# A change to a kernel

A Trainium2 kernel in raw Bass. Each change is traced through the code before it is run; then its result is given, and at the end why.

## The inputs

From the reference program:

~~~python
kernel_name = 'mk_conv_preact_d4_conv_nchw16_r4_758e38'
~~~

The reference program's inputs, by name, type and shape:

~~~text
x: float32 [8, 16, 128, 128]
L0_conv_weights: float32 [16, 16, 3, 3]
L0_conv_biases: float32 [16]
L2_conv_weight: float32 [16, 16, 3, 3]
L3_conv_K: float32 [3, 3, 16, 16]
~~~

## The kernel

This version passes the check below. Parts that the changes do not touch are left out, as marked.

~~~python
import concourse.bass as bass
import numpy as np
from concourse import mybir
from contextlib import ExitStack
B, C, H, W = 8, 16, 128, 128
G = 8
GC = C // G
EPS = 1e-5
TAPS = 3
WIN = 8
OUT_ROWS = WIN - TAPS + 1
NBLK = -(-H // OUT_ROWS)
# ... lines 13 to 15 left out
SPLIT_G = [(0, 4), (4, 4), (8, 4), (12, 4), (16, 4), (20, 2)]
NG = len(SPLIT_G)
WN = TAPS * OP
NMAT = 4
ROUNDS = C // (2 * NMAT)
NCHK = C // NMAT
POWERS = 4
APPLIED = 4
# ... lines 24 to 27 left out
K_HOT = K_TAP + TAPS * OUT_ROWS
# ... lines 29 to 33 left out
def shape_constants():
    c = np.zeros((128, K_ALL), np.float32)
    q = np.arange(128)
    row, ch = q // C, q % C
# ... lines 38 to 49 left out
            res[r * C + k, 1, r - 1, k] = 1.0
    c[:, K_RES:K_RES + WN] = res.reshape(128, WN)
# ... lines 52 to 58 stand in the diff
    c[:, K_EDGE + 1] = row != WIN - 1
    c[:, K_EDGE + 2] = row == 0
    c[:, K_EDGE + 3] = row == WIN - 1
    return c
def at(per, b, n=0):
    return b * per + n
def wait(eng, sem, value):
    if isinstance(value, int) and value <= 0:
        return
    eng.wait_ge(sem, value)
def build(nc, x, w0, b0, w2, w3, consts, y, rows_dram):
    f32, f32r = mybir.dt.float32, mybir.dt.float32r
    ALU, ACT, AX = mybir.AluOpType, mybir.ActivationFunctionType, mybir.AxisListType
    ctx = ExitStack()
    with ctx:
        def sb(name, shape, dt=f32):
            return ctx.enter_context(nc.sbuf_tensor(name, shape, dt))
        def pb(name, shape):
            return ctx.enter_context(nc.psum_tensor(name, shape, f32))
        def sem(name):
            return ctx.enter_context(nc.semaphore(name))
# ... lines 80 to 85 left out
        onehot = cst[:, K_HOT:K_HOT + G]
        edge_keep = cst[:, K_EDGE:K_EDGE + 2]
        edge_drop = cst[:, K_EDGE + 2:K_EDGE + 4]
        ones_mean = sb("ones_mean", [128, 128])
        ones_var = sb("ones_var", [128, 128])
# ... lines 91 to 133 left out
        cA, cC = Conv("A", w0), Conv("C", w2)
        cD = Conv("D", w3, cA.d)
        cA1 = Lodger("A1", cA, cC)
        s_pad = sem("pad_C_ready")
        bias = sb("bias", [OP, 1])
        x1 = sb("x1", [H, C, W])
        x2 = sb("x2", [H, C, W])
# ... lines 141 to 146 stand in the diff
        tC = sb("tC", [128, 6, G])
        pick = sb("pick", [128, 2, G])
        RX, RY, RY2, RZ, RZ2, RC, VT = ([sb(f"{n}{s}", [128, NMAT, 128]) for s in range(2)]
# ... lines 150 to 156 left out
        scl = sb("scl", [128, 4, C])
        conv_ps = [pb(f"conv_ps{i}", [128, 4, W]) for i in range(2)]
        R_ps = [pb(f"R_ps{s}", [128, NMAT, 128]) for s in range(2)]
        V_ps = [pb(f"V_ps{s}", [128, NMAT, 128]) for s in range(2)]
        win_ps = pb("win_ps", [128, 512])
# ... lines 162 to 167 stand in the diff
        sC_bn, sC_sum, sC_ve, sC_sd = (sem(f"rows_C_{n}") for n in ("stat", "sum", "var", "sqrt"))
        s_chainB = sem("chain_B")
# ... lines 170 to 181 left out
        s_Rp = sem("R_product")
        s_Vp = sem("V_product")
        s_R = sem("R_ready")
        s_V = sem("V_ready")
        s_U = sem("U_ready")
        s_half = sem("y_plus_y2_ready")
        s_E = sem("z_plus_z2_ready")
        s_C3 = sem("y_y2_z_ready")
# ... lines 190 to 197 left out
        s_tail = [sem(f"last_win_D{p}_loaded") for p in range(3)]
# ... lines 199 to 201 left out
        def windows_of(groups):
            return sum(SPLIT_G[g][1] for g in groups)
# ... lines 204 to 210 stand in the diff
            second = isinstance(b, int) and b == 1
            win = (cA1 if second else cA).win
            by_sp, by_pool = (s_xsp1, s_xpool1) if second else (s_xsp, cA.s_win)
            if second:
                eng.wait_ge(s_zero, 2)
            else:
                wait(eng, cA.s_dl, at(NG, b - 1, g + 1))
            k0, kn = SPLIT_G[g]
# ... lines 219 to 224 left out
        def store_x1(sp, b):
# ... lines 226 to 228 left out
            for g, (k0, kn) in enumerate(SPLIT_G):
                sp.wait_ge(cA.s_out, at(NG, b, g + 1))
                regular = min(kn, NBLK - 1 - k0)
# ... lines 232 to 238 left out
        def load_x1(sp, b):
            wait(sp, s_keep, at(1, b))
            wait(sp, s_U, at(NCHK, b - 1, 2))
            sp.wait_ge(s_x1d, at(16 * n_x1d, b, 16 * n_x1d))
            for c0 in (0, C // 2):
# ... lines 244 to 250 stand in the diff
        def store_x2_edges(sp, b):
            sp.wait_ge(s_x2, at(NCHK, b, NCHK))
            sp.dma_start(rows_dram[0:1, :, :], x2[H - 1:H, :, :]).then_inc(s_xs, 16)
            sp.dma_start(rows_dram[H + 1:H + 2, :, :], x2[0:1, :, :]).then_inc(s_xs, 16)
        def load_x2(sp, b, g):
            if g == 0:
                wait(sp, cC.s_dl, at(NG, b))
                if isinstance(b, int) and b == 0:
                    sp.wait_ge(cA.s_dl, 2 * NG)
                sp.wait_ge(s_xs, at(16 * n_xs, b, 16 * n_xs))
            k0, kn = SPLIT_G[g]
            regular = min(kn, NBLK - 1 - k0)
# ... lines 263 to 269 stand in the diff
            sp.wait_ge(cC.s_out, at(NG, b, NG))
            wait(sp, cD.s_dl, at(NG, b))
            o, w, last = cC.out, cD.win, NBLK - 1
            above = window_row(last) - OUT_ROWS * (last - 1)
            below = OUT_ROWS * last - (LAST_ROW + 1)
            sp.dma_start(w[C:C + OP, :, :], o[:, :, :]).then_inc(cD.s_win, 16)
            sp.dma_start(w[0:C, 1:last, :], o[OP - C:OP, 0:last - 1, :]).then_inc(cD.s_win, 16)
            sp.dma_start(w[0:C, last, :], o[above * C:(above + 1) * C, last - 1, :]).then_inc(cD.s_win, 16)
            sp.dma_start(w[(WIN - 1) * C:, 0:last - 1, :], o[0:C, 1:last, :]).then_inc(cD.s_win, 16)
# ... lines 279 to 282 left out
        def windows_from_windows_last(sp):
            o, w, last = cC.out, cD.win, NBLK - 1
# ... lines 285 to 297 left out
        def store_y(sp, b, groups=range(NG), done=None):
# ... lines 299 to 301 left out
            wait(sp, s_ycol, at(1, b, 1))
            if 0 in groups:
                sp.dma_start(rows(H - 1, H), cC.out[OP - C:OP, NBLK - 1, :]).then_inc(s_yrow, 16)
            for g in groups:
                k0, kn = SPLIT_G[g]
                wait(sp, cD.s_out, at(NG, b, g + 1))
                for k in reversed(range(k0, k0 + kn)):
                    if k < NBLK - 1:
                        sp.dma_start(rows(OUT_ROWS * k, OUT_ROWS * (k + 1)), cD.out[:, k, :]).then_inc(done, 16)
# ... lines 311 to 322 stand in the diff
            def __call__(self, ins):
                self.n += 1
                ins.then_inc(self.s, 1)
                self.eng.wait_ge(self.s, at(self.per, self.b, self.n))
# ... lines 327 to 333 stand in the diff
        def shares(dve, link, c, b, main, last):
            rows, j = (OP, 2) if is_tail(c, b) else (128, 0)
            link(dve.tensor_tensor(col(c, PART, rows=rows), last, share[0:rows, j + 1:j + 2], ALU.mult))
            dve.scalar_tensor_tensor(col(c, SUM, rows=rows), main, share[0:rows, j:j + 1],
                                     col(c, PART, rows=rows), ALU.mult, ALU.add).then_inc(c.s_stat, 1)
        def win_stats_1(dve, c, b, *parts):
            n, last = (n_x3 if c is cD else n_x), NBLK // 3
            tail = is_tail(c, b)
            rows, src = (OP, cC.out) if tail else (128, c.win)
            for part in parts:
                turn = b if c is cD or (isinstance(b, int) and b == 0) else b - 1
                if c is cA1 and part < 2:
                    dve.wait_ge(*((s_xsp1, 16 * n_xs_sp), (s_xpool1, 16 * n))[part])
                elif c is cA and part == 0:
# ... lines 348 to 354 stand in the diff
                if part == 2:
                    link = Chain(dve, c.s_chain, NWIN, b)
                    link(dve.bn_stats(c.bn[0:rows, last, :], src[:, NBLK - 1, :]))
# ... lines 358 to 363 stand in the diff
            link = Chain(dve, c.s_chain, NWIN, b, NWIN_1)
            rows = OP if is_tail(c, b) else 128
            dve.wait_ge(c.s_sum, at(2, b, 1))
# ... lines 367 to 384 left out
            if is_tail(c, b):
                dve.wait_ge(s_first, 1)
                dve.memset(col(c, SPARE), 0.0).then_inc(c.s_fix, 1)
# ... lines 388 to 390 left out
        def last_window(dve, c):
            return dve.tensor_scalar(c.win[:, NBLK - 1, :], c.win[:, NBLK - 1, :], edge_keep[:, 1:2],
                                     col(c, ADD + 1), ALU.mult, ALU.add)
        def win_stats_3(dve, c, b):
            link = Chain(dve, c.s_chain, NWIN, b, NWIN_1 + NWIN_2)
# ... lines 396 to 402 stand in the diff
            if c is not cA1:
                wait(dve, c.s_acc, at(NG, b))
            if c is cC and isinstance(b, int) and b == 0:
# ... lines 406 to 410 left out
        def low_parts(dve, c, b, g):
            k0, kn = SPLIT_G[g]
            dve.wait_ge(c.s_dh, at(NG, b, g + 1))
            dve.scalar_tensor_tensor(c.d[:, 1, k0:k0 + kn, 1:W + 1], c.win[:, k0:k0 + kn, :], col(c, MEAN),
                                     c.d[:, 0, k0:k0 + kn, 1:W + 1].bitcast(f32),
                                     ALU.subtract, ALU.subtract).then_inc(c.s_dl, 1)
        def high_parts(act, c, b, g):
            k0, kn = SPLIT_G[g]
# ... lines 419 to 429 left out
            if g == 0:
                act.wait_ge(c.s_fix, at(1, b, 1))
                if c is not cA1:
                    wait(act, c.s_acc, at(NG, b))
                if c is cC and isinstance(b, int) and b == 0:
# ... lines 435 to 442 stand in the diff
            rows = OP if is_tail(c, b) else 128
            pe.wait_ge(c.s_stat, at(2, b, 1))
            pe.matmul(win_ps[:, 0:1], same_group[0:rows, :], col(c, SUM, rows=rows), start=True, stop=True)\
                .then_inc(c.s_sum, 1)
        def win_var(pe, c, b):
            rows = OP if is_tail(c, b) else 128
# ... lines 449 to 488 stand in the diff
            if g == 0:
                pe.wait_ge(c.s_w, at(1, b, 1))
            pe.wait_ge(c.s_dl, at(NG, b, g + 1))
            if c is cC:
                pe.wait_ge(s_pad, at(NG, b, g + 1))
            if beside and g < 2:
                pe.wait_ge(s_V0, at(NCHK, b + 1, 2 + g + 1))
            elif g >= 2:
                pe.wait_ge(c.s_out, at(NG, b, g - 1))
            elif prev is not None:
                pe.wait_ge(prev[0].s_out, at(NG, prev[1], NG - 1 + g))
            n = 0
            for dx in range(TAPS):
                for wp, dp in ((0, 0), (0, 1), (1, 0)):
                    ins = pe.matmul(conv_ps[g % 2][0:OP, 0:kn, :], c.w[:, wp, dx * OP:(dx + 1) * OP],
                                    c.d[:, dp, k0:k0 + kn, dx:dx + W], start=n == 0, stop=n == 8)
                    n += 1
            ins.then_inc(c.s_acc, 1)
        def conv_out(act, c, b, g):
            k0, kn = SPLIT_G[g]
# ... lines 509 to 535 left out
        per_R = NCHK * POWERS
# ... lines 537 to 539 left out
        def n_R(r, k, s):
            return 2 * POWERS * r + 2 * k + s + 1
# ... lines 542 to 571 left out
        def pe_norms(pe, b, prev, nxt):
            wait(pe, s_x2, at(NCHK, b))
            for ch in range(NCHK):
                if ch == NCHK - 1:
                    pe_gram(pe, b, 0)
                pe.wait_ge(s_DN, at(NCHK, b, ch + 1))
# ... lines 578 to 583 left out
                    ins = pe.transpose(T_ps[ch][:, m, :], DN[:, NMAT * ch + m, :], ident)
# ... lines 585 to 594 stand in the diff
                    pe.wait_ge(s_abs, at(1, b, 1))
                    pe.transpose(row_ps[0:2 * C, 128:256], sums[:, :, :].rearrange("p a c -> p (a c)"), ident)\
# ... lines 597 to 601 left out
        def products(pe, out, lhsT, rhs, done):
            for m in range(NMAT):
                ins = pe.matmul(out[:, m, :], lhsT[:, m, :], rhs[:, m, :], start=True, stop=True)
            ins.then_inc(done, 1)
        def pe_square(pe, b, r):
# ... lines 607 to 616 stand in the diff
                pe.wait_ge(s_R, at(per_R, b, n_R(r, k - 1, s)))
                products(pe, R_ps[s], (RY, RY, RZ)[k - 1][s], (RY, RY2, RZ)[k - 1][s], s_Rp)
        def pe_apply(pe, b, r, j):
            for s in range(2):
                ch = 2 * r + s
                if j == 1:
                    pe.wait_ge(s_R, at(per_R, b, n_R(r, POWERS - 1, s)))
                else:
                    pe.wait_ge((s_E, s_C3)[j - 2], at(NCHK, b, ch + 1))
                pe.wait_ge(s_V, at(per_V, b, n_V(r, j - 1, s)))
                products(pe, V_ps[s], (RZ2, RX, RC)[j - 1][s], V[ch] if j == 1 else VT[s], s_Vp)
# ... lines 628 to 635 stand in the diff
                    pe_gram(pe, i, j + 1)
# ... lines 637 to 670 stand in the diff
                conv_group(pe, cC, i, g, (cD, i - 1))
            win_mean(pe, cD, i)
# ... lines 673 to 675 left out
        def act_sqrt(act, s_ve, s_sd, out, in_, b):
            act.wait_ge(s_ve, at(1, b, 1))
            act.activation(out, in_, ACT.Sqrt).then_inc(s_sd, 1)
        def act_norms(act, b, prev, nxt):
# ... lines 680 to 695 stand in the diff
        def act_U(act, b, ch):
# ... lines 697 to 701 left out
        def act_DN(act, b, ch):
            if ch == 0:
                act.wait_ge(sB_bn, at(2, b, 2))
                wait(act, s_Gr, at(NCHK, b))
            for g in range(ch * NMAT // GC, (ch + 1) * NMAT // GC):
                ins = act.activation(DN[:, GC * g:GC * (g + 1), :], x1[:, GC * g:GC * (g + 1), :], ACT.Identity,
                                     bias=tB[:, 0, g:g + 1], scale=-1.0)
            ins.then_inc(s_DN, 1)
        def win_sqrt(act, c, b):
            act_sqrt(act, c.s_ve, c.s_sd, col(c, SD), col(c, VE), b)
        def keep_x1(act, b):
            wait(act, s_xs, at(16 * n_xs, b))
            c1 = NMAT * NCHK // 2
            act.activation(x2[:, c1:C, :], x1[:, c1:C, :], ACT.Copy).then_inc(s_keep, 1)
        def act_cycle(act, i, prev, nxt, nxt2):
            act_norms(act, i, prev, nxt)
            for k in range(POWERS):
                act_step(act, i, 0, k, 0)
                if k == 0:
                    act_U(act, i, 0)
# ... lines 722 to 761 stand in the diff
                high_parts(act, cC, i, g)
            for g in range(NG):
                conv_out(act, cC, i, g)
            win_sqrt(act, cD, i)
            for g in range(NG):
# ... lines 767 to 775 stand in the diff
                dve.wait_ge(s_DN, at(NCHK, b, ch + 1))
                dve.tensor_reduce(sums[:, 0, NMAT * ch:NMAT * (ch + 1)], DN[:, NMAT * ch:NMAT * (ch + 1), :],
# ... lines 778 to 808 stand in the diff
            if ch >= 2:
                dve.wait_ge(s_Vp, at(per_Vp, b, n_Vp(0, 2, s)))
            for m in range(NMAT):
                ins = dve.scalar_tensor_tensor(RX[s][:, m, :], R_ps[s][:, m, :],
                                               scl[:, 1, NMAT * ch + m:NMAT * ch + m + 1], ident,
                                               ALU.mult, ALU.subtract)
            ins.then_inc(s_R0, 1)
        def dve_step(dve, b, r, j, s):
            ch = 2 * r + s
            dve.wait_ge(s_Vp, at(per_Vp, b, n_Vp(r, j, s)))
            if j == 0:
                dve.wait_ge(s_V0s, at(NCHK, b, ch + 1))
                if ch == 0:
                    dve.wait_ge(s_sc, at(1, b, 1))
                for m in range(NMAT):
                    ins = dve.scalar_tensor_tensor(V[ch][:, m, :], V_ps[s][:, m, :],
                                                   scl[:, 2, NMAT * ch + m:NMAT * ch + m + 1],
                                                   U[ch][:, m, :], ALU.mult, ALU.add)
                ins.then_inc(s_V, 1)
            elif j < APPLIED - 1:
                dve.wait_ge(s_V, at(per_V, b, n_V(r, 0, s)))
                dve.tensor_tensor(VT[s][:, :, :], V_ps[s][:, :, :], V[ch][:, :, :], ALU.add).then_inc(s_V, 1)
            else:
                dve.wait_ge(s_U, at(NCHK, b, ch + 1))
                if ch == 0:
                    wait(dve, s_xs, at(16 * n_xs, b))
# ... lines 835 to 855 stand in the diff
            n = (cA, cC, cD).index(c) * (2 * TAPS - 1) + (2 * dy if dy else 1)
            dve.tensor_tensor(
                tmp if dy else base,
                c.compact[:, dy, :, :].unsqueeze(2).broadcast_to([128, TAPS, OUT_ROWS, C]),
                tap_mask[:, dy, :].unsqueeze(1).unsqueeze(3).broadcast_to([128, TAPS, OUT_ROWS, C]),
                ALU.mult).then_inc(s_toep, 1)
            dve.wait_ge(s_toep, n)
            if dy:
# ... lines 864 to 958 stand in the diff
            for g in range(NG):
# ... lines 960 to 965 left out
        def pool_pads(pool, b, *groups):
            for g in groups:
                k0, kn = SPLIT_G[g]
# ... lines 969 to 972 left out
        def pool_add(pool, b, ch):
# ... lines 974 to 976 left out
            kept = x1 if ch < 2 else x2
# ... lines 978 to 995 stand in the diff
            pool_powers(pool, i, 0)
# ... lines 997 to 1058 left out
        def _(act):
# ... lines 1060 to 1070 left out
            for g in range(3, NG):
                high_parts(act, cA1, 1, g)
# ... lines 1073 to 1092 stand in the diff
            for g in range(NG):
                low_parts(dve, cA1, 1, g)
        @block.vector
        def _(dve):
            for c in (cA, cA1, cD):
                dve.memset(c.win[:, 0, :], 0.0)
                dve.memset(c.win[:, NBLK - 1, :], 0.0).then_inc(s_zero, 1)
            dve.wait_ge(s_cst, 16)
            dve.wait_ge(s_wld, 16)
# ... lines 1102 to 1113 stand in the diff
        def _(pe):
            pe.wait_ge(s_cst, 16)
# ... lines 1116 to 1118 left out
            for g in range(NG):
                conv_group(pe, cA, 0, g, None)
                if g == 2:
                    win_mean(pe, cA1, 1)
                if g == 3:
# ... lines 1124 to 1132 stand in the diff
    import concourse.bacc as bacc
    from concourse.bass_utils import run_bass_kernel_spmd
# ... lines 1135 to 1152 left out
~~~

## The check

Each version is built for the chip and then run in the instruction-level simulator with its race detector on. The run must end, and the outputs must be finite and agree with the reference within bounds. A version can fail by a data race, a semaphore race, a deadlock, NaN or inf, wrong values, a read of memory that it has not written, or a refusal by the build. The simulator fills memory that was never written with NaN and refuses most reads of bytes that still belong to an earlier tile.

## Change 1, to the kernel above

~~~diff
--- before.py
+++ after.py
@@ -52,7 +52,7 @@
     tap = np.zeros((128, TAPS, OUT_ROWS), np.float32)
     for dy in range(TAPS):
         for r in range(OUT_ROWS):
-            tap[(row == r + dy), dy, r] = 1.0
+            tap[(row == r + dy), dy, r] = 2.0
     c[:, K_TAP:K_TAP + TAPS * OUT_ROWS] = tap.reshape(128, -1)
     c[q, K_HOT + ch // GC] = 1.0
     c[:, K_EDGE + 0] = row != 0
@@ -141,6 +141,7 @@
         DN = sb("DN", [H, C, W])
         st = sb("st", [128, G, 6])
         st_C = sb("st_C", [128, G, 6])
+        dev_C = sb("dev_C", [128, 2, G * 2])
         x1_dram = nc.dram_tensor("x1_dram", (H, C, W), f32, kind="Internal").ap()
         dev = sb("dev", [128, 2, G * 2])
         tB = sb("tB", [128, 6, G])
@@ -162,6 +163,7 @@
         row_ps = pb("row_ps", [128, 512])
         s_xsp = sem("x_loaded_by_sp")
         s_xsp1, s_xpool1 = sem("x_1_loaded_by_sp"), sem("x_1_loaded_by_pool")
+        s_first_C = [sem(f"win_C_group_{g}_loaded") for g in range(2)]
         s_x1d = sem("x1_rows_in_dram")
         s_x1 = sem("x1_rows_loaded")
         sB_bn, sB_sum, sB_ve, sB_sd = (sem(f"rows_B_{n}") for n in ("stat", "sum", "var", "sqrt"))
@@ -204,7 +206,7 @@
         n_xs_sp, n_x = windows_of(SP_X), windows_of(POOL_X)
         n_x1d, n_x1 = NG + 1, 2
         n_xs = NCHK + 2
-        n_x2 = NG + 1
+        n_x2 = NG - 1
         n_x3 = 5
         n_y = NBLK
         def load_x(eng, b, g):
@@ -244,7 +246,7 @@
                 sp.dma_start(x1[:, c0:c0 + C // 2, :], x1_dram[:, c0:c0 + C // 2, :]).then_inc(s_x1, 16)
         def store_x2(sp, b, ch):
             if ch == 0:
-                wait(sp, cC.s_win, at(16 * n_x2, b))
+                wait(sp, cC.s_dl, at(NG, b))
             sp.wait_ge(s_x2, at(NCHK, b, ch + 1))
             cs = slice(NMAT * ch, NMAT * (ch + 1))
             sp.dma_start(rows_dram[1:H + 1, cs, :], x2[:, cs, :]).then_inc(s_xs, 16)
@@ -263,7 +265,8 @@
             def windows(first_row, n):
                 return bass.AP(tensor=rows_dram.tensor, offset=rows_dram.offset + first_row * C * W,
                                ap=[[W, WIN * C], [OUT_ROWS * C * W, n], [1, W]])
-            sp.dma_start(cC.win[:, k0:k0 + regular, :], windows(OUT_ROWS * k0, regular)).then_inc(cC.s_win, 16)
+            sp.dma_start(cC.win[:, k0:k0 + regular, :], windows(OUT_ROWS * k0, regular))\
+                .then_inc(s_first_C[g] if g < 2 else cC.s_win, 16)
             if regular < kn:
                 sp.dma_start(cC.win[:, NBLK - 1:NBLK, :], windows(LAST_ROW + 1, 1)).then_inc(cC.s_win, 16)
         def windows_from_windows(sp, b):
@@ -311,12 +314,10 @@
                     else:
                         first = FULL - (LAST_ROW + 1)
                         sp.dma_start(rows(FULL, H - 1), cD.out[first * C:OP - C, k, :]).then_inc(done, 16)
-        def newton(dve, link, inv, ve, sd, t1, t2):
-            link(dve.reciprocal(t1, sd))
-            link(dve.tensor_tensor(t2, t1, t1, ALU.mult))
-            link(dve.tensor_tensor(t2, t2, ve, ALU.mult))
-            link(dve.tensor_scalar(t2, t2, -0.5, 1.5, ALU.mult, ALU.add))
-            link(dve.tensor_tensor(inv, t1, t2, ALU.mult))
+        def half_rsqrt(dve, link, inv, ve, sd, t):
+            link(dve.reciprocal(t, sd))
+            link(dve.scalar_tensor_tensor(t, ve, t, sd, ALU.mult, ALU.add))
+            link(dve.reciprocal(inv, t))
         class Chain:
             def __init__(self, eng, s, per, b, done=0):
                 self.eng, self.s, self.per, self.b, self.n = eng, s, per, b, done
@@ -327,7 +328,7 @@
         MEAN, NEG, VE, SD, T1, T2, INV, OUTB, DEV, ADD, SPARE, PART, SUM = 0, 1, 2, 3, 4, 5, 6, 7, 8, 10, 12, 13, 14
         def col(c, j, n=1, rows=128):
             return c.col[0:rows, j:j + n]
-        NWIN_1, NWIN_2, NWIN_3 = 3, 8, 5
+        NWIN_1, NWIN_2, NWIN_3 = 3, 8, 3
         NWIN = NWIN_1 + NWIN_2 + NWIN_3 + 2
         def is_tail(c, b):
             return c is cD and isinstance(b, int) and b == B - 1
@@ -348,7 +349,7 @@
                     dve.wait_ge(s_xsp, at(16 * n_xs_sp, turn, 16 * n_xs_sp))
                 elif not tail and c is not cA1 and part == (1 if c is cA else 0):
                     dve.wait_ge(c.s_win, at(16 * n, turn, 16 * n))
-                for j in (range(3), range(3, 6), range(6, last))[part]:
+                for j in (range(3), range(3, 6), range(6, last), ())[part]:
                     if tail:
                         dve.wait_ge(cC.s_out, at(NG, b, (3 * j + 2) // SPLIT_G[0][1] + 1))
                     dve.bn_stats(c.bn[0:rows, j, :], src[:, 3 * j:3 * j + 3, :])
@@ -358,6 +359,8 @@
                     dve.memset(col(c, SPARE), 0.0)
                     dve.bn_aggr(c.mv[0:rows, 0, :], c.bn[0:rows, 0:last, :])
                     link(dve.bn_aggr(c.mv[0:rows, 1, :], c.bn[0:rows, last, :]))
+                if part == 3:
+                    link = Chain(dve, c.s_chain, NWIN, b, NWIN_1 - 1)
                     shares(dve, link, c, b, c.mv[0:rows, 0, 0:1], c.mv[0:rows, 1, 0:1])
                     assert link.n == NWIN_1
         def win_stats_2(dve, c, b):
@@ -396,7 +399,7 @@
             dve.wait_ge(c.s_sum, at(2, b, 2))
             dve.tensor_scalar(col(c, VE), win_ps[:, 1:2], EPS, None, ALU.add).then_inc(c.s_ve, 1)
             dve.wait_ge(c.s_sd, at(1, b, 1))
-            newton(dve, link, col(c, INV), col(c, VE), col(c, SD), col(c, T1), col(c, T2))
+            half_rsqrt(dve, link, col(c, INV), col(c, VE), col(c, SD), col(c, T1))
         def win_weights(dve, c, b):
             conv_weights(dve, Chain(dve, c.s_chain, NWIN, b, NWIN - 2), c, b, col(c, INV))
         def conv_weights(dve, link, c, b, inv):
@@ -435,8 +438,10 @@
                     act.wait_ge(cA.s_acc, 2 * NG)
                 if c is cA:
                     wait(act, cD.s_acc, at(NG, b - 2))
-                if c is cC:
-                    act.wait_ge(c.s_win, at(16 * n_x2, b, 16 * n_x2))
+            if c is cC and g < 2:
+                act.wait_ge(s_first_C[g], at(16, b, 16))
+            if c is cC and g == 2:
+                act.wait_ge(c.s_win, at(16 * n_x2, b, 16 * n_x2))
             act.activation(c.d[:, 0, k0:k0 + kn, 1:W + 1], c.win[:, k0:k0 + kn, :], ACT.Identity,
                            bias=col(c, NEG)).then_inc(c.s_dh, 1)
         def win_mean(pe, c, b):
@@ -449,40 +454,38 @@
             pe.wait_ge(c.s_stat, at(2, b, 2))
             pe.matmul(win_ps[:, 1:2], same_group[0:rows, :], col(c, SUM, rows=rows), start=True, stop=True)\
                 .then_inc(c.s_sum, 1)
-        NROW = 4 + 5
         def row_stats_1(dve, rows, st, s_bn, g0, g1):
             for g in range(g0, g1):
                 ins = dve.bn_stats(st[:, g, :], rows[:, GC * g:GC * (g + 1), :])
             if g1 == G:
                 ins.then_inc(s_bn, 1)
-        def row_stats_2(dve, link, st, s_bn, s_sum, t, b):
+        def row_stats_2(dve, link, st, dev, s_bn, s_sum, t, b):
             mean = t[:, 0, :]
             halves = st[:, :, :].rearrange("p g (a t) -> p (g a) t", t=3)
             dve.wait_ge(s_bn, at(2, b, 1))
             dve.wait_ge(s_sum, at(2, b, 1))
-            link(dve.tensor_reduce(mean, row_ps[:, 0:2 * G].rearrange("p (g a) -> p g a", a=2), AX.X, ALU.add))
+            link(dve.tensor_reduce(mean, row_sums(st)[:, 0:2 * G].rearrange("p (g a) -> p g a", a=2), AX.X, ALU.add))
             d, sq = dev[:, 0, :], dev[:, 1, :]
             link(dve.tensor_tensor(d.rearrange("p (g a) -> p g a", a=2),
                                    halves[:, :, 1].rearrange("p (g a) -> p g a", a=2),
                                    mean.unsqueeze(2).broadcast_to([128, G, 2]), ALU.subtract))
             link(dve.scalar_tensor_tensor(sq, d, float(GC * W // 2), d, ALU.mult, ALU.mult))
             dve.tensor_tensor(sq, sq, halves[:, :, 2], ALU.add).then_inc(s_bn, 1)
-        def row_stats_3(dve, link, s_sum, s_ve, t, b):
-            dve.wait_ge(s_sum, at(2, b, 2))
-            link(dve.tensor_reduce(t[:, 4, :], row_ps[:, 2 * G:4 * G].rearrange("p (g a) -> p g a", a=2),
+        def row_sums(st):
+            return row_ps[:, 0:4 * G] if st is not st_C else row_ps[:, 320:320 + 4 * G]
+        def row_stats_3(dve, link, b):
+            dve.wait_ge(sB_sum, at(2, b, 2))
+            link(dve.tensor_reduce(tB[:, 4, :], row_sums(st)[:, 2 * G:4 * G].rearrange("p (g a) -> p g a", a=2),
                                    AX.X, ALU.add))
-            dve.tensor_scalar(t[:, 2, :], t[:, 4, :], EPS, None, ALU.add).then_inc(s_ve, 1)
-        def row_stats_4(dve, link, s_sd, t, b):
-            dve.wait_ge(s_sd, at(1, b, 1))
-            newton(dve, link, t[:, 1, :], t[:, 2, :], t[:, 3, :], t[:, 4, :], t[:, 5, :])
+            dve.tensor_scalar(tB[:, 2, :], tB[:, 4, :], EPS, None, ALU.add).then_inc(sB_ve, 1)
         def row_mean(pe, st, s_bn, s_sum, b):
             pe.wait_ge(s_bn, at(2, b, 1))
-            pe.matmul(row_ps[:, 0:2 * G], ones_mean[:, :],
+            pe.matmul(row_sums(st)[:, 0:2 * G], ones_mean[:, :],
                       st[:, :, :].rearrange("p g (a t) -> p (g a) t", t=3)[:, :, 1],
                       start=True, stop=True).then_inc(s_sum, 1)
-        def row_var(pe, s_bn, s_sum, b):
+        def row_var(pe, st, dev, s_bn, s_sum, b):
             pe.wait_ge(s_bn, at(2, b, 2))
-            pe.matmul(row_ps[:, 2 * G:4 * G], ones_var[:, :], dev[:, 1, :], start=True, stop=True)\
+            pe.matmul(row_sums(st)[:, 2 * G:4 * G], ones_var[:, :], dev[:, 1, :], start=True, stop=True)\
                 .then_inc(s_sum, 1)
         def conv_group(pe, c, b, g, prev, beside=False):
             k0, kn = SPLIT_G[g]
@@ -585,10 +588,6 @@
                 ins.then_inc(s_T, 1)
             pe_gram(pe, b, 1)
             for g in range(NG):
-                if nxt and prev and g == 1:
-                    win_mean(pe, cA, b + 1)
-                if nxt and prev and g == 5:
-                    win_var(pe, cA, b + 1)
                 if prev:
                     conv_group(pe, cC, b - 1, g, None, True)
                 if g == 2:
@@ -607,10 +606,10 @@
             for s in range(2):
                 ch = 2 * r + s
                 pe.wait_ge(s_R0, at(NCHK, b, ch + 1))
+                products(pe, R_ps[s], RX[s], RX[s], s_Rp)
                 pe.wait_ge(s_V0, at(NCHK, b, ch + 1))
                 if r > 0:
                     pe.wait_ge(s_x2, at(NCHK, b, ch - 1))
-                products(pe, R_ps[s], RX[s], RX[s], s_Rp)
                 products(pe, V_ps[s], RX[s], V[ch], s_Vp)
         def pe_power(pe, b, r, k):
             for s in range(2):
@@ -628,8 +627,13 @@
         def pe_cycle(pe, i, prev, nxt, nxt2):
             pe_norms(pe, i, prev, nxt)
             pe_square(pe, i, 0)
-            for k in range(1, POWERS):
-                pe_power(pe, i, 0, k)
+            if prev and nxt:
+                win_mean(pe, cA, i + 1)
+            pe_power(pe, i, 0, 1)
+            pe_power(pe, i, 0, 2)
+            if prev and nxt:
+                win_var(pe, cA, i + 1)
+            pe_power(pe, i, 0, 3)
             for j in range(1, APPLIED):
                 pe_apply(pe, i, 0, j)
                 if j < 3:
@@ -637,34 +641,37 @@
             for g in range(NG):
                 if prev and nxt:
                     conv_group(pe, cA, i + 1, g, (cC, i - 1))
-                if prev and nxt and g == 2:
+                if prev and nxt and g == 3:
                     win_mean(pe, cD, i - 1)
                 if prev and nxt and g == 4:
                     win_var(pe, cD, i - 1)
             beside = (cA, i + 1) if nxt else (cC, i - 1)
             pe_square(pe, i, 1)
-            for k in range(1, POWERS):
-                pe_power(pe, i, 1, k)
-                if not nxt and k == 1:
-                    win_mean(pe, cD, i - 1)
-                if not nxt and k == 3:
-                    win_var(pe, cD, i - 1)
-            filler = 1 if nxt else 2
-            for j in range(1, APPLIED):
-                pe_apply(pe, i, 1, j)
-                if prev and j == filler:
-                    conv_group(pe, cD, i - 1, 0, beside)
-            if nxt:
-                row_mean(pe, st, sB_bn, sB_sum, i + 1)
-            for g in range(1, NG):
+            if not nxt:
+                win_mean(pe, cD, i - 1)
+            pe_power(pe, i, 1, 1)
+            pe_power(pe, i, 1, 2)
+            if not nxt:
+                win_var(pe, cD, i - 1)
+            pe_power(pe, i, 1, 3)
+            pe_apply(pe, i, 1, 1)
+            if prev and nxt:
+                conv_group(pe, cD, i - 1, 0, beside)
+            pe_apply(pe, i, 1, 2)
+            pe_apply(pe, i, 1, 3)
+            for g in range(1 if nxt else 0, NG):
                 if prev:
                     conv_group(pe, cD, i - 1, g, beside)
-                if nxt and g == 1:
-                    row_var(pe, sB_bn, sB_sum, i + 1)
-                if g == 2:
+                if nxt and g == 2:
+                    row_mean(pe, st, sB_bn, sB_sum, i + 1)
+                if nxt and g == 2 and not prev:
+                    row_var(pe, st, dev, sB_bn, sB_sum, i + 1)
+                if g == (3 if nxt else 2):
                     row_mean(pe, st_C, sC_bn, sC_sum, i)
-                if g == 3:
-                    row_var(pe, sC_bn, sC_sum, i)
+                if nxt and g == 4 and prev:
+                    row_var(pe, st, dev, sB_bn, sB_sum, i + 1)
+                if g == (4 if nxt else 3):
+                    row_var(pe, st_C, dev_C, sC_bn, sC_sum, i)
         def pe_end(pe):
             i = B - 1
             for g in range(NG):
@@ -680,16 +687,15 @@
             for ch in range(NCHK):
                 act.wait_ge(s_T, at(NCHK, b, ch + 1))
                 act.activation(V[ch][:, :, :], T_ps[ch][:, :, :], ACT.Copy).then_inc(s_V0, 1)
+            if isinstance(b, int) and b == 1:
+                high_parts(act, cC, 0, 0)
+                high_parts(act, cC, 0, 1)
             for g in range(NG):
                 if prev and g < 2:
                     high_parts(act, cC, b - 1, 2 + 2 * g)
                     high_parts(act, cC, b - 1, 3 + 2 * g)
                 if prev:
                     conv_out(act, cC, b - 1, g)
-                if nxt and prev and g == 5:
-                    win_sqrt(act, cA, b + 1)
-                if nxt and prev and g >= 3:
-                    high_parts(act, cA, b + 1, g - 3)
         def act_step(act, b, r, k, s):
             act.wait_ge(s_Rp, at(per_R, b, n_R(r, k, s)))
             act.activation((RY, RY2, RZ, RZ2)[k][s][:, :, :], R_ps[s][:, :, :], ACT.Copy).then_inc(s_R, 1)
@@ -722,40 +728,46 @@
                 act_step(act, i, 0, k, 1)
                 if k == 0:
                     act_U(act, i, 1)
-            if nxt and prev:
-                for g in range(3, NG):
+                if prev and nxt and k == 2:
+                    win_sqrt(act, cA, i + 1)
+            if prev and nxt:
+                for g in range(NG):
                     high_parts(act, cA, i + 1, g)
             keep_x1(act, i)
             act_U(act, i, 2)
             act_U(act, i, 3)
-            for g in range(NG):
-                if nxt and prev:
+            if prev and nxt:
+                for g in range(NG):
                     conv_out(act, cA, i + 1, g)
-                if nxt and prev and g >= 3:
-                    high_parts(act, cD, i - 1, g - 3)
-                if nxt and prev and g == 4:
-                    win_sqrt(act, cD, i - 1)
+                    if g == 4:
+                        high_parts(act, cD, i - 1, 0)
+                    if g == 5:
+                        high_parts(act, cD, i - 1, 1)
+                        win_sqrt(act, cD, i - 1)
             for k in range(POWERS):
                 act_step(act, i, 1, k, 0)
                 act_step(act, i, 1, k, 1)
-                if k == 3 and not nxt:
+                if k == 2 and not nxt:
                     win_sqrt(act, cD, i - 1)
-            for g in range(NG):
-                if prev and not (nxt and g < 3):
+            if prev:
+                for g in range(2 if nxt else 0, NG):
                     high_parts(act, cD, i - 1, g)
             for g in range(NG):
                 if prev:
                     conv_out(act, cD, i - 1, g)
-                if nxt and g == 1:
+                if nxt and g == 2:
                     act_DN(act, i + 1, 0)
                     act_DN(act, i + 1, 1)
-                if nxt and g == 2:
+                if nxt and g == 3:
                     act_DN(act, i + 1, 2)
                     act_DN(act, i + 1, 3)
+                if nxt and g == 4:
                     act_sqrt(act, sB_ve, sB_sd, tB[:, 3, :], tB[:, 2, :], i + 1)
-            act_sqrt(act, sC_ve, sC_sd, tC[:, 3, :], tC[:, 2, :], i)
-            high_parts(act, cC, i, 0)
-            high_parts(act, cC, i, 1)
+                if g == (4 if nxt else 3):
+                    act_sqrt(act, sC_ve, sC_sd, col(cC, SD), col(cC, VE), i)
+            if prev:
+                high_parts(act, cC, i, 0)
+                high_parts(act, cC, i, 1)
         def act_end(act):
             i = B - 1
             for g in range(2, NG):
@@ -767,9 +779,9 @@
                 high_parts(act, cD, i, g)
             for g in range(NG):
                 conv_out(act, cD, i, g)
-        NROW_B = NROW + 1
-        perB = NROW_B + 5
-        perRC = NROW + 7
+        NROW_B = 4
+        perB = NROW_B + 8
+        perRC = 14
         def dve_norms(dve, b, prev, nxt):
             link = Chain(dve, s_chainB, perB, b, NROW_B)
             for ch in range(NCHK):
@@ -778,31 +790,37 @@
                                   AX.X, ALU.add, apply_absolute_value=True)
             if prev:
                 low_parts(dve, cC, b - 1, 2)
-                low_parts(dve, cC, b - 1, 3)
             for ch in range(NCHK):
                 dve.wait_ge(s_V0, at(NCHK, b, ch + 1))
                 ins = dve.tensor_reduce(sums[:, 1, NMAT * ch:NMAT * (ch + 1)], V[ch][:, :, :],
                                         AX.X, ALU.add, apply_absolute_value=True)
             ins.then_inc(s_abs, 1)
             if prev:
-                low_parts(dve, cC, b - 1, 4)
-                low_parts(dve, cC, b - 1, 5)
+                low_parts(dve, cC, b - 1, 3)
             dve.wait_ge(s_nT, at(1, b, 1))
             link(dve.tensor_reduce(top[:, :], row_ps[0:2 * C, 128:256], AX.X, ALU.max))
             dve.tensor_scalar(diag[:, :], ident[0:2 * C, 0:2 * C], top[:, :], None, ALU.mult)\
                 .then_inc(s_dg, 1)
-            if nxt and prev:
-                win_stats_2(dve, cA, b + 1)
+            if prev:
+                low_parts(dve, cC, b - 1, 4)
+                low_parts(dve, cC, b - 1, 5)
+                dve_rows_B_end(dve, link, b)
             dve.wait_ge(s_nB, at(1, b, 1))
             link(dve.tensor_copy(norms[:, :], row_ps[:, 256:256 + C]))
             link(dve.tensor_tensor(scl[:, 0, :], norms[:, :], row_ps[:, 256 + C:256 + 2 * C], ALU.mult))
             link(dve.reciprocal(scl[:, 1, :], scl[:, 0, :]))
             dve_R0(dve, b, 0)
-            link(dve.tensor_tensor(scl[:, 2, :].rearrange("p (g a) -> p g a", a=GC),
-                                   scl[:, 1, :].rearrange("p (g a) -> p g a", a=GC),
-                                   tB[:, 4, :].unsqueeze(2).broadcast_to([128, G, GC]), ALU.mult))
+            if not prev:
+                dve_R0(dve, b, 1)
+                dve_rows_B_end(dve, link, b)
+            link(dve.scalar_tensor_tensor(scl[:, 2, :].rearrange("p (g a) -> p g a", a=GC),
+                                          scl[:, 1, :].rearrange("p (g a) -> p g a", a=GC), 0.5,
+                                          tB[:, 4, :].unsqueeze(2).broadcast_to([128, G, GC]),
+                                          ALU.mult, ALU.mult))
             dve.tensor_scalar(scl[:, 3, :], scl[:, 2, :], -1.0, None, ALU.mult).then_inc(s_sc, 1)
-            dve_R0(dve, b, 1)
+            if prev:
+                dve_R0(dve, b, 1)
+            assert link.n == perB, link.n
         def dve_R0(dve, b, ch):
             s = ch % 2
             dve.wait_ge(s_Gr, at(NCHK, b, ch + 1))
@@ -835,21 +853,28 @@
                 dve.tensor_tensor(x2[:, NMAT * ch:NMAT * (ch + 1), :], V_ps[s][:, :, :],
                                   U[ch][:, :, :], ALU.add).then_inc(s_x2, 1)
         def dve_rows_C_mean(dve, link, b):
-            row_stats_2(dve, link, st_C, sC_bn, sC_sum, tC, b)
+            row_stats_2(dve, link, st_C, dev_C, sC_bn, sC_sum, tC, b)
             link(dve.tensor_tensor(pick[:, 0, :], tC[:, 0, :], onehot, ALU.mult))
             link(dve.tensor_reduce(col(cC, MEAN), pick[:, 0, :], AX.X, ALU.add))
             dve.tensor_scalar(col(cC, NEG), col(cC, MEAN), -1.0, None, ALU.mult).then_inc(cC.s_fix, 1)
             link(dve.tensor_copy(col(cC, OUTB), col(cC, MEAN)))
+        def dve_rows_C_var(dve, link, b):
+            dve.wait_ge(sC_sum, at(2, b, 2))
+            link(dve.tensor_reduce(tC[:, 4, :], row_sums(st_C)[:, 2 * G:4 * G].rearrange("p (g a) -> p g a", a=2),
+                                   AX.X, ALU.add))
+            link(dve.tensor_tensor(pick[:, 1, :], tC[:, 4, :], onehot, ALU.mult))
+            link(dve.tensor_reduce(col(cC, T2), pick[:, 1, :], AX.X, ALU.add))
+            dve.tensor_scalar(col(cC, VE), col(cC, T2), EPS, None, ALU.add).then_inc(sC_ve, 1)
         def dve_rows_C_weights(dve, link, b):
-            row_stats_4(dve, link, sC_sd, tC, b)
-            link(dve.tensor_tensor(pick[:, 1, :], tC[:, 1, :], onehot, ALU.mult))
-            link(dve.tensor_reduce(col(cC, INV), pick[:, 1, :], AX.X, ALU.add))
+            dve.wait_ge(sC_sd, at(1, b, 1))
+            half_rsqrt(dve, link, col(cC, INV), col(cC, VE), col(cC, SD), col(cC, T1))
             conv_weights(dve, link, cC, b, col(cC, INV))
             assert link.n == perRC, link.n
         def dve_rows_B_end(dve, link, b):
-            row_stats_4(dve, link, sB_sd, tB, b)
-            link(dve.tensor_tensor(tB[:, 4, :], tB[:, 2, :], tB[:, 1, :], ALU.mult))
-            assert link.n == NROW_B, link.n
+            dve.wait_ge(sB_sd, at(1, b, 1))
+            link(dve.reciprocal(tB[:, 5, :], tB[:, 3, :]))
+            link(dve.tensor_tensor(tB[:, 1, :], tB[:, 2, :], tB[:, 5, :], ALU.mult))
+            link(dve.tensor_tensor(tB[:, 4, :], tB[:, 1, :], tB[:, 3, :], ALU.add))
         def stationary(dve, c, dy):
             base = c.base[:, :].rearrange("p (x r c) -> p x r c", x=TAPS, r=OUT_ROWS)
             tmp = c.scaled[:, :].rearrange("p (x r c) -> p x r c", x=TAPS, r=OUT_ROWS)
@@ -864,95 +889,103 @@
                 dve.tensor_tensor(base, base, tmp, ALU.add).then_inc(s_toep, 1)
                 dve.wait_ge(s_toep, n + 1)
         def dve_cycle(dve, i, prev, nxt, nxt2):
+            middle = prev and nxt
             dve_norms(dve, i, prev, nxt)
-            if nxt and prev:
+            if middle:
+                win_stats_1(dve, cA, i + 1, 2, 3)
+            dve_step(dve, i, 0, 0, 0)
+            if middle:
+                win_stats_2(dve, cA, i + 1)
+            dve_step(dve, i, 0, 0, 1)
+            if middle:
                 win_stats_3(dve, cA, i + 1)
-                win_weights(dve, cA, i + 1)
-                low_parts(dve, cA, i + 1, 0)
-                low_parts(dve, cA, i + 1, 1)
-            dve_step(dve, i, 0, 0, 0)
-            dve_step(dve, i, 0, 0, 1)
-            if nxt and prev:
-                low_parts(dve, cA, i + 1, 2)
-            if not prev:
-                for c in (cC, cD):
-                    for dy in range(TAPS):
-                        stationary(dve, c, dy)
+            if not nxt:
+                win_stats_1(dve, cD, i - 1, 0)
             dve_step(dve, i, 0, 1, 0)
             dve_step(dve, i, 0, 1, 1)
-            if nxt and prev:
-                low_parts(dve, cA, i + 1, 3)
+            if middle:
+                win_weights(dve, cA, i + 1)
+            if not nxt:
+                win_stats_1(dve, cD, i - 1, 1)
             dve_step(dve, i, 0, 2, 0)
             dve_step(dve, i, 0, 2, 1)
-            if nxt and prev:
-                low_parts(dve, cA, i + 1, 4)
-            dve_step(dve, i, 0, 3, 0)
-            dve_step(dve, i, 0, 3, 1)
-            if nxt and prev:
-                low_parts(dve, cA, i + 1, 5)
-                win_stats_1(dve, cD, i - 1, 0, 1, 2)
-            dve_R0(dve, i, 2)
-            dve_R0(dve, i, 3)
-            if prev and nxt:
+            if middle:
+                low_parts(dve, cA, i + 1, 0)
+                dve_step(dve, i, 0, 3, 0)
+                dve_step(dve, i, 0, 3, 1)
+                for g in range(1, NG):
+                    low_parts(dve, cA, i + 1, g)
+                win_stats_1(dve, cD, i - 1, 0, 1, 2, 3)
+                dve_R0(dve, i, 2)
                 win_stats_2(dve, cD, i - 1)
-            if nxt2:
-                win_stats_1(dve, cA, i + 2, 0)
-            if prev and nxt:
+                dve_R0(dve, i, 3)
+                if nxt2:
+                    win_stats_1(dve, cA, i + 2, 0)
                 win_stats_3(dve, cD, i - 1)
                 win_weights(dve, cD, i - 1)
+                low_parts(dve, cD, i - 1, 0)
+            else:
+                dve_R0(dve, i, 2)
+                dve_step(dve, i, 0, 3, 0)
+                dve_R0(dve, i, 3)
+                dve_step(dve, i, 0, 3, 1)
+                if nxt2:
+                    win_stats_1(dve, cA, i + 2, 0)
             if not nxt:
-                win_stats_1(dve, cD, i - 1, 0, 1, 2)
+                win_stats_1(dve, cD, i - 1, 2, 3)
             dve_step(dve, i, 1, 0, 0)
+            if not nxt:
+                win_stats_2(dve, cD, i - 1)
             dve_step(dve, i, 1, 0, 1)
             if not nxt:
-                win_stats_2(dve, cD, i - 1)
                 win_stats_3(dve, cD, i - 1)
                 win_weights(dve, cD, i - 1)
-            if prev:
-                low_parts(dve, cD, i - 1, 0)
             if nxt2:
-                win_stats_1(dve, cA, i + 2, 1, 2)
-            row_stats_1(dve, x2, st_C, sC_bn, 0, G // 2)
+                win_stats_1(dve, cA, i + 2, 1)
+            if nxt:
+                row_stats_1(dve, x2, st_C, sC_bn, 0, G // 2)
             dve_step(dve, i, 1, 1, 0)
             dve_step(dve, i, 1, 1, 1)
-            if prev:
-                low_parts(dve, cD, i - 1, 1)
             if nxt:
                 dve.wait_ge(s_x1, at(16 * n_x1, i + 1, 16 * n_x1))
                 row_stats_1(dve, x1, st, sB_bn, 0, G // 2)
+            else:
+                low_parts(dve, cD, i - 1, 0)
             dve_step(dve, i, 1, 2, 0)
             dve_step(dve, i, 1, 2, 1)
-            if nxt:
-                row_stats_1(dve, x1, st, sB_bn, G // 2, G)
+            if prev:
+                low_parts(dve, cD, i - 1, 1)
             dve_step(dve, i, 1, 3, 0)
             dve_step(dve, i, 1, 3, 1)
+            if prev:
+                low_parts(dve, cD, i - 1, 2)
             if nxt:
                 link_B = Chain(dve, s_chainB, perB, i + 1)
-                row_stats_2(dve, link_B, st, sB_bn, sB_sum, tB, i + 1)
-            if prev:
-                low_parts(dve, cD, i - 1, 2)
-            if nxt:
-                row_stats_3(dve, link_B, sB_sum, sB_ve, tB, i + 1)
+                row_stats_1(dve, x1, st, sB_bn, G // 2, G)
+            if nxt and not prev:
+                row_stats_2(dve, link_B, st, dev, sB_bn, sB_sum, tB, i + 1)
+            if prev:
+                low_parts(dve, cD, i - 1, 3)
             dve.wait_ge(s_x2, at(NCHK, i, NCHK))
-            row_stats_1(dve, x2, st_C, sC_bn, G // 2, G)
-            if prev:
-                low_parts(dve, cD, i - 1, 3)
+            row_stats_1(dve, x2, st_C, sC_bn, G // 2 if nxt else 0, G)
+            if middle:
+                row_stats_2(dve, link_B, st, dev, sB_bn, sB_sum, tB, i + 1)
+            if prev:
+                low_parts(dve, cD, i - 1, 4)
             link = Chain(dve, s_chainC, perRC, i)
             dve_rows_C_mean(dve, link, i)
             if prev:
-                low_parts(dve, cD, i - 1, 4)
-            row_stats_3(dve, link, sC_sum, sC_ve, tC, i)
-            if prev:
                 low_parts(dve, cD, i - 1, 5)
+            if nxt:
+                row_stats_3(dve, link_B, i + 1)
+            dve_rows_C_var(dve, link, i)
             dve_rows_C_weights(dve, link, i)
             low_parts(dve, cC, i, 0)
             low_parts(dve, cC, i, 1)
-            if nxt:
-                dve_rows_B_end(dve, link_B, i + 1)
         def dve_end(dve):
             for g in range(2, NG):
                 low_parts(dve, cC, B - 1, g)
-            win_stats_1(dve, cD, B - 1, 0, 1, 2)
+            win_stats_1(dve, cD, B - 1, 0, 1, 2, 3)
             win_stats_2(dve, cD, B - 1)
             win_stats_3(dve, cD, B - 1)
             win_weights(dve, cD, B - 1)
@@ -978,18 +1011,24 @@
             pool.tensor_tensor(U[ch][:, :, :], V[ch][:, :, :], kept[:, NMAT * ch:NMAT * (ch + 1), :],
                                ALU.add).then_inc(s_U, 1)
         def pool_powers(pool, b, r):
-            for s in range(2):
+            def y_y2(s):
                 pool.wait_ge(s_R, at(per_R, b, n_R(r, 1, s)))
                 pool.tensor_tensor(RC[s][:, :, :], RY[s][:, :, :], RY2[s][:, :, :], ALU.add).then_inc(s_half, 1)
+            def y_y2_z(s):
+                pool.wait_ge(s_R, at(per_R, b, n_R(r, 2, s)))
+                pool.wait_ge(s_half, at(NCHK, b, 2 * r + s + 1))
+                pool.tensor_tensor(RC[s][:, :, :], RC[s][:, :, :], RZ[s][:, :, :], ALU.add).then_inc(s_C3, 1)
+            def z_z2(s):
+                pool.wait_ge(s_R, at(per_R, b, n_R(r, 3, s)))
+                pool.tensor_tensor(RX[s][:, :, :], RZ[s][:, :, :], RZ2[s][:, :, :], ALU.add).then_inc(s_E, 1)
+            y_y2(0)
+            y_y2(1)
+            y_y2_z(0)
+            z_z2(0)
+            z_z2(1)
+            y_y2_z(1)
             pool_add(pool, b, 2 * r)
             pool_add(pool, b, 2 * r + 1)
-            for s in range(2):
-                pool.wait_ge(s_R, at(per_R, b, n_R(r, 3, s)))
-                pool.tensor_tensor(RX[s][:, :, :], RZ[s][:, :, :], RZ2[s][:, :, :], ALU.add).then_inc(s_E, 1)
-            for s in range(2):
-                ch = 2 * r + s
-                pool.wait_ge(s_half, at(NCHK, b, ch + 1))
-                pool.tensor_tensor(RC[s][:, :, :], RC[s][:, :, :], RZ[s][:, :, :], ALU.add).then_inc(s_C3, 1)
         def pool_cycle(pool, i, prev, nxt, nxt2):
             if prev:
                 pool_pads(pool, i - 1, 2, 3, 4, 5)
@@ -1073,20 +1112,22 @@
             for g in range(NG):
                 conv_out(act, cA1, 1, g)
                 if g == 4:
-                    for ch in range(NCHK):
-                        act_DN(act, 0, ch)
-                    act_sqrt(act, sB_ve, sB_sd, tB[:, 3, :], tB[:, 2, :], 0)
+                    act_DN(act, 0, 0)
+                    act_DN(act, 0, 1)
+            act_DN(act, 0, 2)
+            act_DN(act, 0, 3)
+            act_sqrt(act, sB_ve, sB_sd, tB[:, 3, :], tB[:, 2, :], 0)
             cycles(act, act_cycle)
             act_end(act)
         def first_convs(dve):
-            win_stats_1(dve, cA, 0, 0, 1, 2)
+            win_stats_1(dve, cA, 0, 0, 1, 2, 3)
             dve.wait_ge(s_wrest, 16 * 3)
             win_stats_2(dve, cA, 0)
             win_stats_3(dve, cA, 0)
             win_weights(dve, cA, 0)
             for g in range(NG):
                 low_parts(dve, cA, 0, g)
-            win_stats_1(dve, cA1, 1, 0, 1, 2)
+            win_stats_1(dve, cA1, 1, 0, 1, 2, 3)
             win_stats_2(dve, cA1, 1)
             win_stats_3(dve, cA1, 1)
             win_weights(dve, cA1, 1)
@@ -1102,12 +1143,14 @@
             for dy in range(TAPS):
                 stationary(dve, cA, dy)
             first_convs(dve)
+            for c in (cC, cD):
+                for dy in range(TAPS):
+                    stationary(dve, c, dy)
             dve.wait_ge(s_x1, 16 * n_x1)
             row_stats_1(dve, x1, st, sB_bn, 0, G)
             link = Chain(dve, s_chainB, perB, 0)
-            row_stats_2(dve, link, st, sB_bn, sB_sum, tB, 0)
-            row_stats_3(dve, link, sB_sum, sB_ve, tB, 0)
-            dve_rows_B_end(dve, link, 0)
+            row_stats_2(dve, link, st, dev, sB_bn, sB_sum, tB, 0)
+            row_stats_3(dve, link, 0)
             cycles(dve, dve_cycle)
             dve_end(dve)
         @block.tensor
@@ -1124,9 +1167,9 @@
                     win_var(pe, cA1, 1)
             for g in range(NG):
                 conv_group(pe, cA1, 1, g, (cA, 0))
-                if g == 3:
+                if g == 4:
                     row_mean(pe, st, sB_bn, sB_sum, 0)
-            row_var(pe, sB_bn, sB_sum, 0)
+            row_var(pe, st, dev, sB_bn, sB_sum, 0)
             cycles(pe, pe_cycle)
             pe_end(pe)
 def kernel(x, L0_conv_weights, L0_conv_biases, L2_conv_weight, L3_conv_K):
~~~

### Trace

1. Diff inventory.
- Constants: `tap` becomes 2.0. New SBUF `dev_C`, new `s_first_C[0..1]`; `n_x2` goes from 7 to 5.
- `store_x2` waits on `cC.s_dl`; `load_x2` splits its semaphores.
- `newton` becomes `half_rsqrt`; `NWIN_3` 5 to 3; `win_stats_1` gains part 3.
- `high_parts` gets new C waits. Row sums of C move to `row_ps[:, 320:352]`.
- PE: `win_mean`/`win_var`, `row_mean`/`row_var` and `pe_square` are reordered.
- ACT: sqrt, DN and `high_parts` move. For batch 0, C groups 0 and 1 move into `act_norms(b=1)`.
- DVE: a large reorder, with new chain totals 12 (B) and 14 (C).
- Pool: power sums are reordered. Preamble: stationaries and DN move.

2. Scale. `half_rsqrt` gives t = 1/sd, then ve/sd + sd, about 2·sd, then its reciprocal, about 0.5/sd. Taps of 2.0 cancel the half. For B, `tB[:,4]` is ve/sd + sd and `scl[:,2]` carries 0.5. Finite and equivalent by the printed lines; how `res` enters the weights is left out.

3. Chain counts. B: `row_stats_2` links 3 and `row_stats_3` 1, so `NROW_B = 4`. Norms link top, three in `dve_rows_B_end`, the copy, two for `scl` 0 and 1, and `scl` 2: 8. Total 12 = `perB`. C: 3 + 3 + 3 + 3, plus 2 in `conv_weights`, is 14. Window: part 2 links 2, part 3 restarts at `NWIN_1 - 1 = 2` and `shares` makes 3. The asserts hold.

4. Window loads of C. Seven DMAs exist: six regular and one last. Groups 0 and 1 go to their own semaphores, leaving 5 = `NG - 1`. Could `rows_dram` be overwritten while read? `store_x2` waits for `cC.s_dl` at 6b. Each `s_dl` follows `s_dh`, and ACT issues group 2 only after `cC.s_win` reaches 80(b+1), groups 0 and 1 after `s_first_C`. All loads are behind that wait; it closes.

5. Cycle 0 end. DVE blocks in `low_parts(dve, cC, 0, 0)` until ACT runs `high_parts(act, cC, 0, 0)` in `act_norms(1)`, behind four `s_T` waits. PE's transposes need `s_DN` for batch 1, produced by ACT inside cycle 0 after `sB_bn` reaches 4. DVE supplies that before blocking. PE also needs `row_var` C, whose `sC_bn` increment precedes the block. No cycle is visible. The body of `cycles` is left out, so whether trip 1 has an integer `b` cannot be read.

6. Mid-trip windows. DVE does `win_stats_1(cA, i+1, 2, 3)`, step (0,0), then `win_stats_2`. PE's `win_mean` follows `pe_square(0)`, needing only both `R0`s. `win_var` follows power 2, and `win_sqrt` is behind ACT k = 2. No step waits on a later one. For D, `win_mean` comes after conv group 3 and `win_sqrt` after `conv_out` 5, and those convs need only A's low parts, already issued. Closed.

7. Pool. `z_z2` overwrites `RX[s]` after `s_R` of k = 3; PE's V product from `RX[s]` precedes power 3 on PE, where matmuls complete in order. `y_y2_z(1)` reads `RZ[1]` late; PE's apply 3 waits `s_C3` before the next `pe_square`, so ACT's next `RZ` write is behind it. Both `RC` updates are joined by `s_half`. Closed.

8. `pe_square` issues the R product before waiting on `s_V0`. It writes only `R_ps[s]`, protected by `s_R0`; `V_ps[s]` still follows `s_V0` and `s_x2`. Closed.

9. The `row_ps` bank. It is `[128, 512]` fp32, exactly one 2 KiB bank. B sums use columns 0:32 and C sums 320:352, so the bytes are disjoint. Is every PE write there ordered with every DVE read? Middle trip, DVE order:
- `row_stats_1(dve, x2, st_C, sC_bn, ...)` raises `sC_bn` to 2i+1;
- `row_stats_2(..., st, dev, ...)` waits `sB_sum` and reads `row_ps[:, 0:16]`;
- `low_parts` D 4, then `dve_rows_C_mean` reads columns 320:336;
- `low_parts` D 5, then `row_stats_3` reads columns 16:32.

PE order: g = 2 `row_mean` B; g = 3 conv, then `row_mean` C; g = 4 conv, `row_var` B, `row_var` C.

10. First pair. `row_mean` C waits `sC_bn` 2i+1, raised before DVE's B read. Conv group 3 waits `cD.s_dl` for low part 3, also earlier, and `s_out` of group 1, which ACT raises before its DN work. None follows DVE's `tensor_reduce` of `row_ps[:, 0:16]`. PE may therefore write columns 320:336 while DVE reads the same bank on all 128 partitions.

11. Second pair. `row_var` B raises `sB_sum` to its second value, and DVE then reads columns 16:32. PE goes straight on to `row_var` C, waiting only `sC_bn` 2i+2, which `dve_rows_C_mean` raised before `row_stats_3`. Nothing orders this read with that write. The same holds for `row_var` B against the DVE read of columns 320:336: its `sB_bn` was raised before that read.

12. Did the old order have this? There `row_mean` C waited an `sC_bn` raised after `row_stats_3` had read B's sums, and `row_var` B waited the `sB_bn` raised after the mean read. The old printed sequence alternated strictly. The change removes that alternation. The Trainium skill's PSUM page says a TensorE write and a VectorE read of one bank and quadrant at once raise a collision even at disjoint columns, and that guarding goes by bank, not address.

13. Data of the two sets otherwise. `dev_C` is written by `row_stats_2` before `row_var` C reads it; `dev` and `dev_C` never mix. Each row matmul is a single `start=True` group, so clearing the bits of the bank costs no partial sum. Values stay right if no collision occurs.

14. Last trip, i = 7. PE starts D at g = 0, `row_mean` C at g = 2, `row_var` C at g = 3; only C sums live there, so it alternates. Cycle 0 does `row_var` B directly after `row_mean` B, but its `row_stats_3` read still faces `row_mean` C unordered, as `sC_bn` precedes it.

15. Weighing. Counts, scale, loads and waits close. What remains is the shared `row_ps` bank in cycle 0 and the middle trips: PE writes and DVE reads with no ordering wait, disjoint in bytes. The forecast is a PSUM bank conflict reported as a race, less than certain because the bytes do not overlap.

Verdict before the run: it fails with a data race (chance of passing: 45 in 100).

### Result

The version failed with a data race.

~~~text
PsumBankConflict: PSUM bank conflict (core 0): DVE READ(row_ps) and the earlier PE WRITE(row_ps) both use PSUM bank 7, partitions 0-31, and nothing orders them: the earlier instruction is PE instruction #280 and engine DVE is only synchronized with PE instructions through #279.
Prior Instruction I-4411 :  PE Matmult wait:S[rows_C_stat]>=2 out=[dt.float32@row_ps_set+336:[[512, 128], [1, 16]]] in=[dt.float32@dev_C_set+16:[[32, 128], [1, 16]], dt.float32@ones_var_set:[[128, 128], [1, 128]]] start_tensor_calc=True stop_tensor_calc=True tile_size=(128, 128) tile_position=(0, 0)  update:S[rows_C_sum]++1
Current Instruction I-2446 : DVE TensorReduce wait:S[rows_B_sum]>=4 out=[dt.float32@tB_set+32:[[48, 128], [1, 8]]] in=[dt.float32@row_ps_set+16:[[512, 128], [2, 8], [1, 2]]] op=AluOpType.add axis=AxisListType.X  update:S[chain_B]++1
~~~

## Trying a fix

Step 11 found it: the write is `row_var` C (`rows_C_stat>=2`, columns 336:352), the read is `row_stats_3` for B (`rows_B_sum>=4`, 16:32), both in bank 7. Separate banks cure every B/C pairing and keep the new order; `win_ps` is idle by then, by the printed lines.

~~~diff
--- before.py
+++ after.py
@@ -473,5 +473,5 @@
             dve.tensor_tensor(sq, sq, halves[:, :, 2], ALU.add).then_inc(s_bn, 1)
         def row_sums(st):
-            return row_ps[:, 0:4 * G] if st is not st_C else row_ps[:, 320:320 + 4 * G]
+            return row_ps[:, 0:4 * G] if st is not st_C else win_ps[:, 320:320 + 4 * G]
         def row_stats_3(dve, link, b):
             dve.wait_ge(sB_sum, at(2, b, 2))
~~~

B alone then alternates in `row_ps`. In `win_ps`, `row_mean` C waits an `sC_bn` raised after the window reads, and the next `win_mean` waits an `s_stat` raised after C's reads. No PSUM is added and no accumulation is open. Left-out uses of `win_ps`, or a fault in the middle trips that the first one hid, remain the risk. Chance of passing: 83 in 100.

The patched version passed the check.

The pass confirms that separating the banks removes the reported conflict, and the simulator's check found no other fault; the patched version was not run on a chip. It cures the fault and keeps the new order; of the change it replaces only the line that put C's sums in columns 320:352 of `row_ps`. That `win_ps` is idle by then rests on left-out lines as well: lines 367 to 384, in `win_stats_2`, likely hold a window read. Waits in PE would be another place, one per B/C pair.

## Why change 1 failed

The PSUM page of the Trainium skill decides it: a TensorE write and a VectorE read are kept apart by bank and quadrant, not by address. Before the change, DVE order supplied that: each wait of a row-sum matmul was met only after the other set's last read. On a chip, accesses that overlap in time would raise `PSUM_COLLISION`, mostly with wrong read data, by the same page.

The trace in hindsight. Steps 9 to 12 decided it; step 11 names the reported pair, though for the middle trips. Step 14 is false for cycle 0: "its `row_stats_3` read still faces `row_mean` C unordered". `dve_rows_C_mean` comes first on DVE and waits for `sC_sum`, which orders `row_mean` C; the unordered write is `row_var` C. Step 6 is false in "needing only both `R0`s": `pe_square` also waits `s_V0`. It is also false in "those convs need only A's low parts": `conv_group` also waits `c.s_w` and the `s_out` of earlier groups. The report confirms the cycle 0 conflict alone. The middle-trip pairs of steps 10 and 11 follow from the code; the patched version has none of them, since the banks differ. Step 5 left the body of `cycles` open, and step 2 left open how `res` enters the weights; the pass supports both conclusions in the simulator.

To carry over. When chains in which two engines access one PSUM bank and quadrant are interleaved anew, check that any two accesses by different engines are ordered, whichever comes first: here, every PE write against each DVE read of the other chain. Check the first trip as well as a middle one; disjoint columns do not help.
